# A change to a kernel

A Trainium2 kernel in raw Bass. Each change is traced through the code before it is run; then its result is given, and at the end why.

## The inputs

From the reference program:

~~~python
kernel_name = 'mk_flamingo_gated_d2_seqx_r4_995c9c'
~~~

The reference program's inputs, by name, type and shape:

~~~text
x: float32 [8, 256, 512]
ctx_2048: float32 [8, 256, 512]
g_xattn: float32 [2]
g_ffn: float32 [2]
L0_xattn_ssm_kernel: float32 [32, 512]
L0_xattn_D: float32 [32]
L0_ffn_w1: float32 [2048, 512]
L0_ffn_b1: float32 [2048]
L0_ffn_w2: float32 [512, 2048]
L0_ffn_b2: float32 [512]
L1_xattn_theta_w: float32 [128, 256]
L1_xattn_theta_b: float32 [128]
L1_xattn_phi_w: float32 [128, 256]
L1_xattn_phi_b: float32 [128]
L1_xattn_g_w: float32 [128, 256]
L1_xattn_g_b: float32 [128]
L1_xattn_ln_gamma: float32 [128, 512]
L1_xattn_ln_beta: float32 [128, 512]
L1_xattn_out_w: float32 [256, 128]
L1_xattn_out_b: float32 [256]
L1_ffn_w1: float32 [2048, 512]
L1_ffn_g1: float32 [512]
L1_ffn_w2: float32 [2048, 512]
L1_ffn_g2: float32 [512]
L1_ffn_w3: float32 [512, 2048]
L1_ffn_g3: float32 [2048]
~~~

## The kernel

This version passes the check below. Parts that the changes do not touch are left out, as marked.

~~~python
from contextlib import ExitStack, contextmanager
import concourse.bass as bass
from concourse import mybir
F32 = mybir.dt.float32
BF16 = mybir.dt.bfloat16
I16 = mybir.dt.int16
ALU = mybir.AluOpType
ACT = mybir.ActivationFunctionType
AX = mybir.AxisListType.X
RED = bass.bass_isa.ReduceOp
ds = bass.ds
P = 128
# ... lines 13 to 17 left out
class Steps:
    def __init__(self, eng, sem):
        self.eng, self.sem, self.base, self.k = eng, sem, 0, 0
    def done(self, ins):
        ins.then_inc(self.sem, 1)
        self.k += 1
    def wait(self):
        self.eng.wait_ge(self.sem, self.base + self.k)
    @contextmanager
    def loop(self, times, per):
        outer, before = self.base, self.k
        with self.eng.Fori(0, times) as i:
            self.base, self.k = outer + before + i * per, 0
            yield i
            assert self.k == per, (self.k, per)
        self.base, self.k = outer, before + times * per
def flamingo_gated_block(nc, x_d, ctx_d, g_xattn_d, g_ffn_d, ssm_d, D_d, fw1_d, fb1_d, fw2_d, fb2_d,
                         theta_w_d, theta_b_d, phi_w_d, phi_b_d, g_w_d, g_b_d, gamma_d, beta_d,
                         out_w_d, out_b_d, bw1_d, bg1_d, bw2_d, bg2_d, bw3_d, bg3_d, out_d):
    NB, DM, L = x_d.shape
    HEADS = ssm_d.shape[0]
    HD = DM // HEADS
    FF = fw1_d.shape[0]
    NT = NB * DM // P
    TB = DM // P
    LB = L // P
    FT = FF // P
    G = 4
    NG = NT // G
    HT = P // HD
    LAT = theta_w_d.shape[0]
    ROWS = LB * NB
    PAIRS = HD * 4 + HD // 2
    NPAD = P
    KLEN = NPAD + L
# ... lines 53 to 56 left out
    with ExitStack() as ctx:
        def sb(name, shape, dt=F32):
            return ctx.enter_context(nc.sbuf_tensor(name, shape, dt))
        def sem(name):
            return ctx.enter_context(nc.semaphore(name))
        KB = 256
        arena = sb("arena", [P, 176 * KB])
        def cut(kib, words, dt=F32):
            a = arena[:, int(kib * KB):int(kib * KB) + words]
            return a if dt == F32 else a.bitcast(dt)
        turn = sb("turn", [P, 16 * KB])
        x_res = cut(0, NT * L).rearrange("p (t l) -> p t l", t=NT)
        ctxT = cut(32, ROWS * DM).rearrange("p (r c) -> p r c", r=ROWS)
# ... lines 70 to 76 stand in the diff
        at += 2 * ROWS * 12 * 4 / 1024
        qdup = cut(at, 2 * ROWS * 16).rearrange("p (s r i) -> p s r i", s=2, r=ROWS)
        at += 2 * ROWS * 16 * 4 / 1024
        assert at <= 130
        hid = cut(0, NG * FT * L).rearrange("p (q f n) -> p q f n", q=NG, f=FT)
        order2 = [(q + 2) % NG for q in range(NG)]
        gated = cut(96, P)
# ... lines 84 to 86 left out
        fw1T = cut(144, 4096, BF16).rearrange("p (k f) -> p k f", k=LB)
# ... lines 88 to 109 left out
        hqi = cut(96, 1024, I16)
        hqb = cut(100, 1024, BF16)
        hqT = cut(104, 1024, BF16).rearrange("p (f n) -> p f n", f=FT)
        g12 = cut(164, 2 * L).rearrange("p (j n) -> p j n", j=2)
# ... lines 114 to 120 stand in the diff
        w2i = turn[:, 2048:3072].bitcast(I16)
        w2b = turn[:, 3072:4096].bitcast(BF16)
        hqi2 = turn[:, 0:2048].bitcast(I16).rearrange("p (s n) -> p s n", s=2)
        tmp2 = turn[:, 2048:2048 + 2 * L].rearrange("p (s n) -> p s n", s=2)
        tmp3 = tmp2
        identf = sb("identf", [P, P])
        identb = sb("identb", [P, P], BF16)
        mean_w = sb("mean_w", [P, P])
        mhalf = sb("mhalf", [P, G])
        eps_ln = sb("eps_ln", [P, G])
# ... lines 131 to 138 stand in the diff
        iw1 = sb("iw1", [P, FT])
        sw2 = sb("sw2", [P, LB])
        iw2 = sb("iw2", [P, LB])
# ... lines 142 to 145 left out
        mv2 = sb("mv2", [P, 2, G, 2])
        ve = sb("ve", [P, G])
        rstd2 = sb("rstd2", [P, 2, G])
# ... lines 149 to 164 left out
        gamma = late[:, 1024:1536]
        beta = late[:, 1536:2048]
# ... lines 167 to 173 stand in the diff
        asum = sb("asum", [P, 3, FT // 2])
        scol = sb("scol", [P, 3])
        smean = sb("smean", [P, 3])
        inv_s = sb("inv_s", [P, 3])
# ... lines 178 to 183 left out
        ps = ctx.enter_context(nc.psum_tensor("ps", [P, 8, 512], F32))
# ... lines 185 to 195 stand in the diff
        bsum_ready bsum_all binv_ready bw_in bw_ready btot_ready ath_ready
# ... lines 197 to 200 left out
        sil_done h_done sq_done r5_ready hg_done qs3_ready hqi3_ready hqb_ready hT_tr hT_out dn_done fin_done
# ... lines 202 to 208 stand in the diff
        toep_in = [sem(f"toep_in{s}") for s in range(2)]
        x_in = [sem(f"x_in{g}") for g in range(NG)]
        c_in = [sem(f"c_in{g}") for g in range(NG)]
        block = ctx.enter_context(nc.Block())
# ... lines 213 to 274 stand in the diff
                x1_made(sp, G * g + G - 2)
                x1_made(sp, G * g + G - 1)
                rows = slice(t, t + TB * (G - 1) + 1, TB)
                sp.dma_start(x1_d[:, rows, :], x_res[:, rows, :]).then_inc(S["x1_saved"], 16)
            sp.wait_ge(S["x1_saved"], 16 * NG)
            for c in range(1, LB):
                if c == 1:
                    sp.wait_ge(S["xqb_ready"], NG)
                else:
                    sp.wait_ge(S["w2_used"], c - 1)
                sp.dma_start(raw2[c % 2], w2c[c]).then_inc(w2_in[c % 2], 16)
            for g in range(NG):
# ... lines 287 to 289 left out
                sp.dma_start(x_res[:, G * g:G * g + G, :], x1_d[:, G * g:G * g + G, :]).then_inc(x1_back[g], 16)
# ... lines 291 to 304 left out
            def turned(dst, w, n):
                rows = tern_d[w].rearrange("(f k) -> f k", k=L if w < 2 else FF)
                src = rows[n * L:(n + 1) * L, :] if w < 2 else rows[:, n * L:(n + 1) * L]
                sp.dma_start_transpose(dst.bitcast(I16), src).then_inc(S["bw_in"], 16)
# ... lines 309 to 315 left out
            sp.dma_start(g3, bcast_rows(bg3_d, FF)).then_inc(S["gs_in"], 16)
            sp.dma_start(g12[:, 0, :], bcast_rows(bg1_d, L)).then_inc(S["gs_in"], 16)
            sp.dma_start(g12[:, 1, :], bcast_rows(bg2_d, L)).then_inc(S["gs_in"], 16)
            with sp.Fori(0, NT) as t:
                sp.wait_ge(S["fin_done"], t + 2)
                sp.dma_start(out_rows[:, ds(t, 1), :], x_res[:, ds(t, 1), :]).then_inc(S["stored"], 16)
            sp.wait_ge(S["stored"], 16 * NT)
        @block.gpsimd
# ... lines 324 to 330 stand in the diff
            pool.memset(mhalf[:, :], -0.5).then_inc(S["consts_set"], 1)
            pool.memset(eps_ln[:, :], LN_EPS).then_inc(S["consts_set"], 1)
            pool.memset(neg1[:, :], -1.0).then_inc(S["consts_set"], 1)
            for n, value in ((1, 1.0), (2, RMS_EPS)):
                pool.memset(rms_w[:, n:n + 1], value).then_inc(S["consts_set"], 1)
# ... lines 336 to 340 left out
            def rsqrt(dst, var, eps, tmp, ready):
                n = dst.shape[1]
                po.done(pool.tensor_tensor(tmp, var, eps[:, 0:n], ALU.add))
                po.wait()
                pool.tensor_tensor(dst, tmp, mhalf[:, 0:n], ALU.pow).then_inc(ready, 1)
            def norm_scales(g, ready, stats, used):
                u = g % 2
                pool.wait_ge(stats, G * g + G)
                po.done(pool.tensor_tensor(ve[:, :], mv2[:, u, :, 1], eps_ln[:, :], ALU.add))
                if g >= 1:
                    pool.wait_ge(ready, g)
                if g >= 2:
                    pool.wait_ge(used, G * (g - 1))
                po.done(pool.tensor_tensor(nmean[:, :], mv2[:, u, :, 0], neg1[:, :], ALU.mult))
                po.wait()
# ... lines 356 to 370 stand in the diff
                dst = kv[:, u].rearrange("p b (r n) -> p (b r) n", n=PAIRS)
                a = cdup[:, u, :, 0:8].unsqueeze(2).to_broadcast([P, ROWS, 4, 8])
                shifted = bass.AP(cdup.tensor, cdup[:, u].offset, [list(cdup.ap[0]), [12, ROWS], [1, 4], [1, 8]])
                pool.tensor_tensor(dst[:, :, 0:32].rearrange("p r (d i) -> p r d i", d=4), a, shifted, ALU.mult)
                pool.tensor_tensor(dst[:, :, 32:36], cdup[:, u, :, 0:4], cdup[:, u, :, 4:8],
                                   ALU.mult).then_inc(S["kv_ready"], 1)
            def add_halves(h, u):
                pool.wait_ge(S["prod_done"], h + 3)
                x = half[u]
                po.done(pool.tensor_tensor(x[:, :, 0:16], x[:, :, 0:16], x[:, :, 16:32], ALU.add))
# ... lines 381 to 389 stand in the diff
                for u in range(2):
                    add_halves(2 * i + u, u)
                    pairs(2 * i + u + 3, 1 - u)
            add_halves(HEADS - 4, 0)
            pairs(HEADS - 1, 1)
            for h in range(HEADS - 3, HEADS):
# ... lines 396 to 402 stand in the diff
                        pool.wait_ge(S["x1_out"], n + 1)
                        pool.tensor_tensor(x_res[:, order1[n], :], tmp1[:, pool_adds.index(n), :], x_res[:, order1[n], :],
                                           ALU.add).then_inc(S["x1_pool"], 1)
                norm_scales(g, S["rs1"], S["st1"], S["xn1_ready"])
            pool.wait_ge(S["amax_ready"], 1)
            pool.partition_all_reduce(amg[:, 0:1], am1[:, 0:1], P, RED.max).then_inc(S["amax_all"], 1)
            pool.wait_ge(S["xq_tr"], NG)
            for c in range(LB):
                pool.wait_ge(S["w2_used"], c + 1)
                if c >= 1:
                    pool.wait_ge(S["w2T_made"], c)
                pool.tensor_scalar(w2b, w2i, 1.0, 0.0, ALU.mult, ALU.add).then_inc(S["w2b_ready"], 1)
# ... lines 415 to 474 left out
        def _(act):
            ac = Steps(act, S["act_steps"])
            act.nop().then_inc(S["gelu_done"], 4)
            def normalise_tile(dst, t, n, ready):
# ... lines 479 to 570 stand in the diff
                dst = tmp1[:, pool_adds.index(n), :] if n in pool_adds else x_res[:, order1[n], :]
                act.activation(dst, ps[:, n % 8, :], ACT.Copy,
                               accum_out=row_sum[:, n:n + 1] if n < G else None).then_inc(S["x1_out"], 1)
            def first_stats():
# ... lines 575 to 577 left out
                for j in range(G):
                    ac.done(act.activation(junk1[:, j, :], x_res[:, order1[j], :], ACT.Square, bias=neg_mean[:, j:j + 1],
                                           accum_out=sq_sum[:, j:j + 1]))
                act.activation(mv2[:, 0, :, 0], neg_mean[:, :], ACT.Copy, scale=-1.0)
                ac.wait()
                act.activation(mv2[:, 0, :, 1], sq_sum[:, :], ACT.Copy, scale=1.0 / L).then_inc(S["st1"], G)
# ... lines 584 to 586 left out
                normalise_tile(xn1[:, order1[n], :], order1[n], n, S["xn1_ready"])
# ... lines 588 to 597 left out
            def quant_x(g):
# ... lines 599 to 601 left out
                act.activation(wqi[:, g % 2, 0:tiles * L], xn1[:, G * g:G * g + tiles, :].rearrange("p t l -> p (t l)"),
                               ACT.Copy, scale=isx[:, 0:1]).then_inc(S["xqi_ready"], 1)
            def gelu(r, q, tiles):
                for f in tiles:
                    act.wait_ge(S["mm1_done"], FT * r + f + 1)
# ... lines 607 to 613 stand in the diff
            first, second = range(FT // 2), range(FT // 2, FT)
# ... lines 615 to 618 left out
            def w2_quant(c):
                act.wait_ge(S["w2_scaled"], c + 1)
                if c >= 1:
                    act.wait_ge(S["w2b_ready"], c)
                act.activation(w2i, raw2[c % 2], ACT.Copy, scale=iw2[:, c:c + 1]).then_inc(S["w2_used"], 1)
            gelu(1, 3, range(12))
            act.wait_ge(S["xq_tr"], NG)
            w2_quant(0)
            gelu(1, 3, range(12, FT))
            act.wait_ge(S["x1_saved"], 16 * NG)
# ... lines 629 to 672 left out
            def exps(b, p):
                for k in range(4):
                    act.wait_ge(S["mx_ready"], 4 * b + k + 1)
                    act.activation(prob[:, p, k, :], ps[:, 3 + k, :], ACT.Exp, bias=nmx[:, k:k + 1],
                                   accum_out=rsum[:, k:k + 1]).then_inc(S["exp_done"], 1)
# ... lines 678 to 716 left out
            def silu(t, s, c):
                act.wait_ge(S["upa_done"], 4 * t + c + 1)
                act.activation(sil[:, c, :], ps[:, 3 + c % 2, :], ACT.Silu,
                               scale=q4[:, 11 + 2 * s:12 + 2 * s]).then_inc(S["sil_done"], 1)
            def h_quant(t, s):
                act.wait_ge(S["qs3_ready"], t + 1)
                for n in range(2):
                    act.activation(hqi[:, n * FF // 2:(n + 1) * FF // 2], hg[:, s, n * FF // 2:(n + 1) * FF // 2], ACT.Copy,
                                   scale=q4[:, 24:25]).then_inc(S["hqi3_ready"], 1)
# ... lines 726 to 730 left out
            def h_squares(t, s, n):
# ... lines 732 to 734 left out
                act.activation(junk[:, sl], hh[:, s, sl], ACT.Square, scale=FF ** -0.5,
                               accum_out=q4[:, 16 + n:17 + n]).then_inc(S["sq_done"], 1)
# ... lines 737 to 762 left out
        def _(pe):
            pe.nop().then_inc(S["y_ready"], 2)
            pe.wait_ge(S["consts_set"], 8)
            def weight_T(up, src, dst):
                for n in range(16):
                    kk, j = n // 4, n % 4
# ... lines 769 to 794 stand in the diff
                    if u % 2 == 0:
                        pe.wait_ge(toep_in[u // 2], 16 * i + 16)
                    pe.wait_ge(S["kv_ready"], h + 3)
                    pe.wait_ge(S["prod_done"], h + 1)
# ... lines 799 to 805 stand in the diff
                four_heads(i)
            pe.wait_ge(S["bsum_ready"], 1)
            pe.wait_ge(S["prod_done"], HEADS // 2 + 1)
            pe.matmul(ps[:, 0, NB * PAIRS:NB * PAIRS + 3], mean_w[:, :], scol[:, :], start=True, stop=True).then_inc(S["bsum_all"], 1)
# ... lines 810 to 821 stand in the diff
                    pe.wait_ge(S["o_done"], HEADS + 2)
# ... lines 823 to 827 left out
                for l in range(LB):
                    src = qT[:, l * NB + b, half * P:(half + 1) * P]
# ... lines 830 to 832 left out
            def rows_T(g):
# ... lines 834 to 836 left out
                dst = bank_bf(4 + 2 * (g % 2), 2)
# ... lines 838 to 840 left out
            def mm1(r, tiles):
                pe.wait_ge(S["xq_out"], r + 1)
                for f in tiles:
                    pe.wait_ge(S["gelu_done"], FT * r + f + 1)
                    for k in range(LB):
                        last = pe.matmul(ps[:, f % 4, :], fw1T[:, k, f * P:(f + 1) * P], xqT[:, k, ds(L * r, L)],
                                         start=(k == 0), stop=(k == LB - 1))
# ... lines 848 to 853 stand in the diff
            rows_T(3)
            mm1(1, range(FT // 2, FT))
            def w2_T(c, s):
                pe.wait_ge(S["w2b_ready"], c + 1)
                pe.wait_ge(S["w2T_out"], c + 1)
                weight_T(False, w2b, bank_bf(4 + 2 * s, 2)).then_inc(S["w2T_made"], 1)
            pe.wait_ge(S["xq_out"], NG)
# ... lines 861 to 866 left out
            pe.wait_ge(S["gelu_done"], NG * FT + 4)
# ... lines 868 to 1034 left out
        def _(v):
# ... lines 1036 to 1045 left out
            def stats(tiles, g, ready, used, made=None):
# ... lines 1047 to 1055 left out
                for j in range(len(tiles)):
                    v.bn_aggr(mv2[:, u, j, :], bn2[:, u, j, :]).then_inc(ready, 1)
            def q_copy(t):
# ... lines 1059 to 1102 stand in the diff
                pd, qd = prod[u], qdup[:, u]
                y = ps[:, 4 * u:4 * u + 4, 0:NB * PAIRS].rearrange("p l (b n) -> p l b n", n=PAIRS)
                v.wait_ge(S["y_ready"], h + 3)
                v.wait_ge(S["qd_ready"], h + 1)
                dv.done(v.tensor_tensor(spread(pd[:, :, 1:], [[32, ROWS], [9, 3], [1, 8]]), y[:, :, :, 8:32],
                                        spread(qd, [[16, ROWS], [0, 3], [1, 8]]), ALU.mult))
                v.tensor_tensor(spread(pd, [[32, ROWS], [9, 4]]), y[:, :, :, 32:36],
                                spread(qd[:, :, 4:], [[16, ROWS], [1, 4]]), ALU.mult)
                v.tensor_tensor(pd[:, :, 28:32], y[:, :, :, 32:36], spread(qd, [[16, ROWS], [1, 4]]), ALU.mult)
                dv.wait()
                dv.done(v.tensor_tensor(y[:, :, :, 0:32], y[:, :, :, 0:32],
                                        spread(qd, [[16, ROWS], [1, 4], [1, 8]]), ALU.mult))
# ... lines 1115 to 1127 stand in the diff
            dv.wait()
            dv.done(v.tensor_scalar(inv_s[:, :], smean[:, :], QUANT_EPS, None, ALU.add))
# ... lines 1130 to 1138 stand in the diff
                    dv.done(v.tensor_reduce(amax[:, n:n + 1], xn1[:, order1[n], :], AX, ALU.max, apply_absolute_value=True))
            for g in range(1, NG):
                stats([x_res[:, order1[G * g + j], :] for j in range(G)], g, S["st1"], S["rs1"],
# ... lines 1142 to 1193 left out
                v.tensor_copy(*w2T_place(c)).then_inc(S["w2T_out"], 1)
# ... lines 1195 to 1201 left out
            for n in range(7):
# ... lines 1203 to 1206 left out
                if n == 3:
                    dv.wait()
                    v.wait_ge(S["w2_scaled"], LB)
# ... lines 1210 to 1214 left out
            for f in range(G):
                v.wait_ge(S["gelu_done"], NG * FT - G + f + 1 + 4)
# ... lines 1217 to 1225 left out
            v.tensor_copy(hq[:, 0, 2:4, :].rearrange("p f n -> p (f n)"), hqi2[:, 0, 2 * L:4 * L])
# ... lines 1227 to 1233 stand in the diff
                for c in range(0 if q else 1, 4):
# ... lines 1235 to 1239 left out
            def to_residual(k):
                t = G * order2[k // G] + k % G
                v.wait_ge(S["xb_added"], k + 1)
                v.tensor_tensor(x_res[:, t, :], tmp2[:, k % 2, :], x_res[:, t, :], ALU.add).then_inc(S["x2_done"], 1)
# ... lines 1244 to 1318 left out
            def attn_end(b):
                for o in range(2):
                    row = ds(2 * b + o, 1)
# ... lines 1322 to 1489 left out
~~~

## The check

Each version is built for the chip and then run in the instruction-level simulator with its race detector on. The run must end, and the outputs must be finite and agree with the reference within bounds. A version can fail by a data race, a semaphore race, a deadlock, NaN or inf, wrong values, a read of memory that it has not written, or a refusal by the build. The simulator fills memory that was never written with NaN and refuses most reads of bytes that still belong to an earlier tile.

## Change 1, to the kernel above

~~~diff
--- before.py
+++ after.py
@@ -70,7 +70,6 @@
         xn1 = cut(32, NT * L).rearrange("p (t l) -> p t l", t=NT)
         qT = cut(64, ROWS * DM).rearrange("p (r c) -> p r c", r=ROWS)
         ctx_nat = cut(96, NT * L).rearrange("p (t l) -> p t l", t=NT)
-        raw = [cut(160, 2048), cut(168, 2048), cut(112, 2048), cut(120, 2048)]
         kv = cut(96, 2 * LB * NB * PAIRS).rearrange("p (s b n) -> p s b n", s=2, b=LB)
         at = 96 + 2 * LB * NB * PAIRS * 4 / 1024
         cdup = cut(at, 2 * ROWS * 12).rearrange("p (s r i) -> p s r i", s=2, r=ROWS)
@@ -114,7 +113,7 @@
         g3 = cut(168, 2048)
         wqi = turn[:, 0:2048].bitcast(I16).rearrange("p (s n) -> p s n", s=2)
         wqb = turn[:, 2048:4096].bitcast(BF16).rearrange("p (s n) -> p s n", s=2)
-        x0 = turn[:, 0:4 * L].rearrange("p (s l) -> p s l", s=4)
+        x0 = turn[:, 0:8 * L].rearrange("p (s l) -> p s l", s=8)
         toep = cut(130, 4 * L).rearrange("p (s l) -> p s l", s=4)
         prod, half = [[m.rearrange("p (r n) -> p r n", r=ROWS) for m in (turn[:, a:a + ROWS * 32], turn[:, a + 1024:a + 1024 + ROWS * 32])]
                       for a in (0, 2048)]
@@ -131,8 +130,9 @@
         rms_w = sb("rms_w", [P, 4])
         gates = sb("gates", [P, 4])
         tg = sb("tg", [P, 4])
-        crev = cut(138, 2 * L).rearrange("p (s l n) -> p s l n", s=2, l=LB)
+        b1n = cut(142, P)[0:FT, :]
         kpad = cut(132, KLEN)[0:HEADS, :]
+        kern = cut(138, L)[0:HEADS, :]
         dcol = sb("dcol", [HEADS, 1])
         b1 = sb("b1", [P, FT])
         sw1 = sb("sw1", [P, FT])
@@ -167,7 +167,7 @@
         raw2 = [late[:, :], turn[:, 0:2048]]
         tint = late[:, :].bitcast(I16).rearrange("p (s n) -> p s n", s=4)
         traw = [cut(160 + 4 * c, 2 * L) for c in range(4)]
-        TC = 3 * FF * L // (2 * P * L)
+        TC, WC = 3 * FF * L // (2 * P * L), FF * L // (2 * P * L)
         w3raw = cut(100, 8 * P).rearrange("p (n k) -> p n k", n=8)
         cols3 = sb("cols3", [P, 4])
         gbb = sb("gbb", [P, LAT])
@@ -185,11 +185,12 @@
         def bank_bf(b, n=1):
             return ps[:, b:b + n, :].rearrange("p b n -> p (b n)").bitcast(BF16)
         kpad_d = nc.dram_tensor("kpad_d", [HEADS, KLEN], F32, kind="Internal").ap()
+        w1_d = nc.dram_tensor("w1_d", [FF * L], I16, kind="Internal").ap()
         tern_d = nc.dram_tensor("tern_d", [3, FF * L], I16, kind="Internal").ap()
         x1_d = nc.dram_tensor("x1_d", [P, NT, L], F32, kind="Internal").ap()
         names = """consts_set ident_zeroed small_in gate_in k_in kz d_added k_stored
-        w2_scaled w2_used w2b_ready w2T_made w2T_out w_used sw_ready wqb_ready wT_made wT_out xn1_ready
-        c_rev c_tr c_out q_tr q_out st0 rs0 xn0_ready
+        w2_scaled w2_used w2b_ready w2T_made w2T_out sw_ready w1_in w1_ready b1_tr b1_out xn1_ready
+        c_tr c_out q_tr q_out_dve q_out_act st0 rs0 xn0_ready
         kv_ready y_ready cd_ready qd_ready prod_done o_done tern_used
         gated_made back_tr x1_out x1_pool b2_ready xb_added st1 rs1 x1_saved amax_ready amax_all sx_ready s1_ready xqi_ready xqb_ready xq_tr xq_out
         mm1_done gelu_done hmax_ready hmax_all sx2_ready hqi_ready hq_ready mm2_done a_out x2_done
@@ -202,7 +203,6 @@
         stored dve_steps pool_steps act_steps tanh_done swd_ready swb_made swb_out""".split()
         S = {n: sem(n) for n in names}
         x1_back = [sem(f"x1_back{g}") for g in range(NG)]
-        w_in = [sem(f"w_in{s}") for s in range(4)]
         w2_in = [sem(f"w2_in{s}") for s in range(2)]
         traw_in = [sem(f"traw_in{s}") for s in range(4)]
         tint_out = [sem(f"tint_out{s}") for s in range(4)]
@@ -213,62 +213,75 @@
         def bcast_rows(ap, n):
             return bass.AP(ap.tensor, ap.offset, [[0, P], [1, n]])
         order1 = [t for half in range(TB) for t in range(half, NT, TB)]
+        def sums_of(h):
+            return range(12 * h // 7, 12 * (h + 1) // 7) if h < 14 else ()
+        def w1_of(h):
+            return (h // 2,) if h % 2 and h < 2 * WC else ()
+        def values_of(h):
+            return range(12 * (h - 16) // 7, 12 * (h - 15) // 7) if 16 <= h < 30 else ()
+        stream = [item for h in range(HEADS) for item in
+                  [("sum", k) for k in sums_of(h)] + [("w1", n) for n in w1_of(h)] + [("value", k) for k in values_of(h)]]
+        place = {item: m for m, item in enumerate(stream)}
         pool_adds = [n for n in range(G, NT) if n % 2 == 1]
         def x1_made(eng, n):
             if n in pool_adds:
                 eng.wait_ge(S["x1_pool"], pool_adds.index(n) + 1)
             else:
                 eng.wait_ge(S["x1_out"], n + 1)
-        def w1T_place(c):
-            return fw1T[:, :, c * L:(c + 1) * L], bank_bf(2 * c, 2).rearrange("p (k n) -> p k n", k=LB)
         def w2T_place(c):
             return fw2T[:, :, c * P:(c + 1) * P], bank_bf(4 + 2 * (c % 2), 2).rearrange("p (f o) -> p f o", f=FT)
         @block.sync
         def _(sp):
+            sp.dma_start(kern, ssm_d).then_inc(S["k_in"], 16)
+            sp.dma_start(dcol[:, :], D_d.rearrange("(h o) -> h o", o=1)).then_inc(S["k_in"], 16)
             for g in range(NG):
                 sp.dma_start(x_res[:, G * g:G * g + G, :], x_rows[:, G * g:G * g + G, :]).then_inc(x_in[g], 16)
                 sp.dma_start(ctx_nat[:, G * g:G * g + G, :], ctx_rows[:, G * g:G * g + G, :]).then_inc(c_in[g], 16)
                 if g == 0:
-                    sp.dma_start(kpad[:, NPAD:KLEN], ssm_d).then_inc(S["k_in"], 16)
-                    sp.dma_start(dcol[:, :], D_d.rearrange("(h o) -> h o", o=1)).then_inc(S["k_in"], 16)
                     sp.dma_start(gates[:, 0:2], bcast_rows(g_xattn_d, 2)).then_inc(S["gate_in"], 16)
                     sp.dma_start(gates[:, 2:4], bcast_rows(g_ffn_d, 2)).then_inc(S["gate_in"], 16)
-            sp.wait_ge(S["d_added"], 1)
-            sp.dma_start(kpad_d, kpad[:, :]).then_inc(S["k_stored"], 16)
-            sp.dma_start(b1[:, :], fb1_d.rearrange("(f p) -> p f", p=P), allow_slow_non_contiguous=True).then_inc(S["small_in"], 16)
+            sp.dma_start(b1n, fb1_d.rearrange("(f p) -> f p", p=P)).then_inc(S["small_in"], 16)
             sp.dma_start(b2b[:, :], bcast_rows(fb2_d, L)).then_inc(S["small_in"], 16)
-            w1c = fw1_d.rearrange("(c j p) k -> c p j k", j=4, p=P)
             w2c = fw2_d.rearrange("(c p) f -> c p f", p=P)
-            for c in range(4):
-                if c >= 2:
-                    sp.wait_ge(S["c_rev"], G * (c + 1))
-                sp.dma_start(raw[c].rearrange("p (j k) -> p j k", j=4), w1c[c]).then_inc(w_in[c], 16)
+            def halves(m):
+                return m.rearrange("p (s k) -> p s k", s=2)
+            def w1_chunk(n):
+                return (fw1_d.rearrange("(n s p) k -> n p s k", s=2, p=P)[n],
+                        w1_d.rearrange("(n s p k) -> n p s k", s=2, p=P, k=L)[n], halves)
             def chunk(k):
                 w, n = k // 8, k % 8
                 if w < 2:
                     src = (bw1_d, bw2_d)[w].rearrange("(n s p) k -> n p s k", s=2, p=P)[n]
                     dst = tern_d[w].rearrange("(n s p k) -> n p s k", s=2, p=P, k=L)[n]
-                    return src, dst, lambda m: m.rearrange("p (s k) -> p s k", s=2)
+                    return src, dst, halves
                 src = bw3_d.rearrange("(r p) (c k) -> r c p k", p=P, c=2)[n // 2, n % 2]
                 dst = tern_d[2].rearrange("(r p c k) -> r c p k", p=P, c=2, k=2 * L)[n // 2, n % 2]
                 return src, dst, lambda m: m
-            def tern_load(m):
-                src, dst, split = chunk(m % TC)
+            def load(m):
+                kind, k = stream[m]
+                src, dst, split = (w1_chunk if kind == "w1" else chunk)(k)
                 sp.dma_start(split(traw[m % 4]), src).then_inc(traw_in[m % 4], 16)
-            def tern_store(k):
-                src, dst, split = chunk(k)
-                sp.dma_start(dst, split(tint[:, k % 4, :])).then_inc(tint_out[k % 4], 16)
+            def store(n):
+                src, dst, split = w1_chunk(n) if n < WC else chunk(n - WC)
+                sp.dma_start(dst, split(tint[:, n % 4, :])).then_inc(tint_out[n % 4], 16)
             for m in range(4):
-                sp.wait_ge(S["w_used"], m // 2 + 1)
-                tern_load(m)
-            for m in range(2 * TC):
+                load(m)
+            for m, (kind, k) in enumerate(stream):
+                if kind == "value" and k == 4:
+                    for c in range(4):
+                        sp.wait_ge(tint_out[c], 16 * WC // 4)
+                    for n in range(4):
+                        sp.dma_start_transpose(fw1T[:, :, n * L:(n + 1) * L].bitcast(I16),
+                                               w1_d.rearrange("(f k) -> f k", k=L)[n * L:(n + 1) * L, :]).then_inc(S["w1_in"], 16)
                 sp.wait_ge(S["tern_used"], m + 1)
-                if m >= TC:
-                    tern_store(m - TC)
-                if m + 4 < 2 * TC:
-                    tern_load(m + 4)
+                if kind == "w1":
+                    store(k)
+                if kind == "value":
+                    store(WC + k)
+                if m + 4 < len(stream):
+                    load(m + 4)
             for c in range(4):
-                sp.wait_ge(tint_out[c], 16 * TC // 4)
+                sp.wait_ge(tint_out[c], 16 * (WC + TC) // 4)
             sp.dma_start(raw2[0], w2c[0]).then_inc(w2_in[0], 16)
             for g in range(NG):
                 t = order1[G * g]
@@ -324,7 +337,7 @@
         def _(pool):
             po = Steps(pool, S["pool_steps"])
             pool.nop().then_inc(S["kv_ready"], 2)
-            pool.memset(kpad[:, 0:NPAD], 0.0).then_inc(S["kz"], 1)
+            pool.memset(kpad[:, L:KLEN], 0.0).then_inc(S["kz"], 1)
             pool.memset(identf[:, :], 0.0).then_inc(S["ident_zeroed"], 1)
             pool.memset(identb[:, :], 0.0).then_inc(S["ident_zeroed"], 1)
             pool.memset(mean_w[:, :], 1.0 / P).then_inc(S["consts_set"], 1)
@@ -356,15 +369,22 @@
                 po.done(pool.tensor_tensor(rstd2[:, u, :], ve[:, :], mhalf[:, :], ALU.pow))
                 po.wait()
                 pool.tensor_tensor(shift2[:, u, :], nmean[:, :], rstd2[:, u, :], ALU.mult).then_inc(ready, 1)
-            for t in range(NT):
-                if t % G == 0:
-                    norm_scales(t // G, S["rs0"], S["st0"], S["xn0_ready"])
-                    pool.wait_ge(c_in[t // G], 16)
-                if t >= 2:
-                    pool.wait_ge(S["c_tr"], t - 1)
-                row = ctx_nat[:, t, :]
-                backwards = bass.AP(row.tensor, row.offset + P - 1, [list(row.ap[0]), [P, LB], [-1, P]])
-                pool.tensor_scalar(crev[:, t % 2, :, :], backwards, 1.0, 0.0, ALU.mult, ALU.add).then_inc(S["c_rev"], 1)
+            for g in range(NG):
+                pool.wait_ge(S["st0"], G * g + G)
+                if g >= 1:
+                    pool.wait_ge(S["xn0_ready"], G * g)
+                po.done(pool.tensor_tensor(ve[:, :], mv2[:, g % 2, :, 1], eps_ln[:, :], ALU.add))
+                po.wait()
+                pool.tensor_tensor(rstd2[:, g % 2, :], ve[:, :], mhalf[:, :], ALU.pow).then_inc(S["rs0"], 1)
+                pool.wait_ge(S["rs0"], g + 1)
+                for j in range(G):
+                    t = G * g + j
+                    if t >= 8:
+                        pool.wait_ge(S["q_tr"], t - 7)
+                    row = x_res[:, t, :]
+                    backwards = bass.AP(row.tensor, row.offset + P - 1, [list(row.ap[0]), [P, LB], [-1, P]])
+                    pool.tensor_scalar(x0[:, t % 8, :].rearrange("p (l n) -> p l n", l=LB), backwards, mv2[:, g % 2, j, 0:1], rstd2[:, g % 2, j:j + 1],
+                                       ALU.subtract, ALU.mult).then_inc(S["xn0_ready"], 1)
             def pairs(h, u):
                 pool.wait_ge(S["cd_ready"], h + 1)
                 pool.wait_ge(S["y_ready"], h + 1)
@@ -381,9 +401,6 @@
                 po.wait()
                 pool.tensor_tensor(qT[:, :, ds(HD * h, HD)], x[:, :, 0:8], x[:, :, 8:16], ALU.add).then_inc(S["o_done"], 1)
             pairs(0, 0)
-            for c in range(2):
-                pool.wait_ge(S["w_used"], c + 1)
-                pool.tensor_scalar(wqb[:, c % 2, :], wqi[:, c % 2, :], 1.0, 0.0, ALU.mult, ALU.add).then_inc(S["wqb_ready"], 1)
             pairs(1, 1)
             pairs(2, 0)
             with po.loop(HEADS // 2 - 2, 2) as i:
@@ -396,7 +413,7 @@
                 add_halves(h, h % 2)
             pool.wait_ge(S["tanh_done"], 1)
             pool.wait_ge(S["y_ready"], HEADS + 1)
-            pool.tensor_tensor(gated, identf[:, :], tg[:, 0:1].to_broadcast([P, P]), ALU.mult).then_inc(S["gated_made"], 1)
+            pool.tensor_tensor(gated, bass.AP(identf[:, :].tensor, identf[:, :].offset + P - 1, [list(identf[:, :].ap[0]), [-1, P]]), tg[:, 0:1].to_broadcast([P, P]), ALU.mult).then_inc(S["gated_made"], 1)
             for g in range(NG):
                 for n in range(G * g, G * g + G):
                     if n in pool_adds:
@@ -479,92 +496,86 @@
                 g, j = n // G, n % G
                 act.activation(dst, x_res[:, t, :], ACT.Identity, scale=rstd2[:, g % 2, j:j + 1],
                                bias=shift2[:, g % 2, j:j + 1]).then_inc(ready, 1)
+            def channels(m, t):
+                b, half = t // 2, t % 2
+                return m[:, :, half * P:(half + 1) * P].rearrange("p (l b) c -> p l b c", b=NB)[:, :, b, :]
             def c_copy(t):
-                b, half = t // 2, t % 2
                 act.wait_ge(S["c_tr"], t + 1)
-                dst = ctxT[:, :, half * P:(half + 1) * P].rearrange("p (l b) c -> p l b c", b=NB)[:, :, b, :]
-                act.activation(dst, ps[:, 4 + t % 2, :].rearrange("p (l c) -> p l c", l=LB), ACT.Copy).then_inc(S["c_out"], 1)
-            for t in range(NT):
-                if t % G == 0:
-                    act.wait_ge(S["rs0"], t // G + 1)
-                if t >= 4:
-                    act.wait_ge(S["q_tr"], t - 3)
-                normalise_tile(x0[:, t % 4, :], t, t, S["xn0_ready"])
-                c_copy(t)
-            def quant(c):
-                act.wait_ge(S["sw_ready"], c + 1)
-                if c >= 2:
-                    act.wait_ge(S["wqb_ready"], c - 1)
-                for j in range(4):
-                    f = 4 * c + j
-                    last = act.activation(wqi[:, c % 2, j * L:(j + 1) * L], raw[c][:, j * L:(j + 1) * L],
-                                          ACT.Copy, scale=iw1[:, f:f + 1])
-                last.then_inc(S["w_used"], 1)
-            toeplitz = bass.AP(kpad_d.tensor, kpad_d.offset + NPAD - (P - 1), [[2 * KLEN, HEADS // 2], [1, P], [KLEN, 2], [1, L]])
+                act.activation(channels(ctxT, t), ps[:, t % 4, :].rearrange("p (l c) -> p l c", l=LB),
+                               ACT.Copy).then_inc(S["c_out"], 1)
+            def q_copy(t):
+                act.wait_ge(S["q_tr"], t + 1)
+                act.activation(channels(qT, t), ps[:, 4 + t % 4, :].rearrange("p (l c) -> p l c", l=LB),
+                               ACT.Copy).then_inc(S["q_out_act"], 1)
+            toeplitz = bass.AP(kpad_d.tensor, kpad_d.offset, [[2 * KLEN, HEADS // 2], [1, P], [KLEN, 2], [1, L]])
             def toep_load(r, s):
                 act.dma_start(toep[:, 2 * s:2 * s + 2, :],
-                              toeplitz[ds(r, 1)].rearrange("a p h l -> (a p) h l")).then_inc(toep_in[s], 16)
+                              toeplitz[r]).then_inc(toep_in[s], 16)
+            act.wait_ge(S["d_added"], 1)
+            act.dma_start(kpad_d, kpad[:, :]).then_inc(S["k_stored"], 16)
             act.wait_ge(S["gate_in"], 32)
             act.activation(tg[:, :], gates[:, :], ACT.Tanh).then_inc(S["tanh_done"], 1)
-            act.wait_ge(S["k_stored"], 16)
-            toep_load(0, 0)
-            toep_load(1, 1)
-            act.wait_ge(S["c_out"], NT)
+            for g in range(NG):
+                for t in range(G * g, G * g + G):
+                    c_copy(t)
+                if g == 0:
+                    act.wait_ge(S["k_stored"], 16)
+                    toep_load(0, 0)
+                    toep_load(1, 1)
+                for t in range(G * g + 1, G * g + G, 2):
+                    if g < NG - 1:
+                        q_copy(t)
             def repeat_c(h, u):
                 act.wait_ge(S["kv_ready"], h + 1)
                 csr = ctxT[:, :, ds(HD * h, HD)]
                 act.activation(cdup[:, u, :, 0:8], csr, ACT.Copy)
                 act.activation(cdup[:, u, :, 8:12], csr[:, :, 0:4], ACT.Copy).then_inc(S["cd_ready"], 1)
             repeat_c(0, 0)
-            act.wait_ge(S["q_tr"], NT)
-            for c in range(4):
-                quant(c)
+            for t in range(NT - 3, NT, 2):
+                q_copy(t)
             repeat_c(1, 1)
-            act.wait_ge(S["q_out"], NT)
+            act.wait_ge(S["q_out_dve"], NT // 2)
+            act.wait_ge(S["q_out_act"], NT // 2)
             def repeat_q(h, u):
                 act.wait_ge(S["prod_done"], h + 1)
                 act.activation(qdup[:, u].rearrange("p r (d i) -> p r d i", d=2),
                                qT[:, :, ds(HD * h, HD)].unsqueeze(2).to_broadcast([P, ROWS, 2, 8]),
                                ACT.Copy).then_inc(S["qd_ready"], 1)
-            def magnitudes(k, n):
-                act.wait_ge(traw_in[n], 16 * (k + 1))
-                col = asum.rearrange("p w r -> p (w r)")[:, ds(4 * k + n, 1)]
-                act.activation(traw[n], traw[n], ACT.Abs, accum_out=col).then_inc(S["tern_used"], 1)
+            def arrived(item):
+                m = place[item]
+                act.wait_ge(traw_in[m % 4], 16 * (m // 4 + 1))
+                return traw[m % 4]
+            def magnitudes(k):
+                raw = arrived(("sum", k))
+                act.activation(raw, raw, ACT.Abs, accum_out=asum.rearrange("p w r -> p (w r)")[:, k:k + 1]).then_inc(S["tern_used"], 1)
+            def w1_quant(n):
+                raw = arrived(("w1", n))
+                act.wait_ge(S["sw_ready"], n + 1)
+                if n >= 4:
+                    act.wait_ge(tint_out[n % 4], 16 * (n // 4))
+                for j in range(2):
+                    last = act.activation(tint[:, n % 4, j * L:(j + 1) * L], raw[:, j * L:(j + 1) * L], ACT.Copy,
+                                          scale=iw1[:, 2 * n + j:2 * n + j + 1])
+                last.then_inc(S["tern_used"], 1)
             def ternary(k):
-                w, n = k // 8, k % 4
-                act.wait_ge(traw_in[n], 16 * (TC // 4 + k // 4 + 1))
-                if k >= 4:
-                    act.wait_ge(tint_out[n], 16 * (k // 4))
-                act.activation(tint[:, n, :], traw[n], ACT.Tanh, scale=inv_s[:, w:w + 1]).then_inc(S["tern_used"], 1)
-            def two_heads(i, steps, slot):
-                for u in range(2):
-                    repeat_q(2 * i + u + 1, 1 - u)
-                    repeat_c(2 * i + u + 2, u)
-                    if u and slot is not None:
-                        act.wait_ge(S["y_ready"], 2 * i + 4)
-                        toep_load(i + 2, slot)
-                    steps(u)
-            act.wait_ge(S["w_used"], 4)
+                raw, n = arrived(("value", k)), WC + k
+                act.wait_ge(tint_out[n % 4], 16 * (n // 4))
+                act.activation(tint[:, n % 4, :], raw, ACT.Tanh, scale=inv_s[:, k // 8:k // 8 + 1]).then_inc(S["tern_used"], 1)
             repeat_q(0, 0)
-            def sums(i):
-                def steps(u):
-                    for n in range(2 * u, 2 * u + 2):
-                        magnitudes(i, n)
-                return steps
-            def values(i):
-                def steps(u):
-                    for k in range(12 * (2 * i + u - 16) // 7, 12 * (2 * i + u - 15) // 7):
-                        if k == 0:
-                            act.wait_ge(S["binv_ready"], 1)
-                        ternary(k)
-                return steps
-            with act.Fori(0, 3) as i:
-                for v2 in range(2):
-                    two_heads(2 * i + v2, sums(2 * i + v2), v2)
-            for i in range(6, 8):
-                two_heads(i, lambda u: None, i % 2)
-            for i in range(8, 15):
-                two_heads(i, values(i), i % 2 if i < 14 else None)
+            for h in range(HEADS - 2):
+                repeat_q(h + 1, 1 - h % 2)
+                repeat_c(h + 2, h % 2)
+                if h % 2 and h < HEADS - 4:
+                    act.wait_ge(S["y_ready"], h + 3)
+                    toep_load(h // 2 + 2, h // 2 % 2)
+                for k in sums_of(h):
+                    magnitudes(k)
+                for n in w1_of(h):
+                    w1_quant(n)
+                if h == 16:
+                    act.wait_ge(S["binv_ready"], 1)
+                for k in values_of(h):
+                    ternary(k)
             repeat_q(HEADS - 1, 1)
             def x1_copy(n):
                 act.wait_ge(S["back_tr"], n + 1)
@@ -607,7 +618,7 @@
                     act.activation(hid[:, q, f, :], ps[:, f % 4, :],
                                    ACT.Gelu, bias=b1[:, f:f + 1], scale=s1[:, f:f + 1]).then_inc(S["gelu_done"], 1)
             act.wait_ge(S["sx_ready"], 1)
-            act.wait_ge(S["small_in"], 32)
+            act.wait_ge(S["b1_out"], 1)
             quant_x(0)
             quant_x(1)
             act.wait_ge(S["s1_ready"], 1)
@@ -769,26 +780,24 @@
                     at = j * L + kk * P if up else n * P
                     last = pe.transpose(dst[:, n * P:(n + 1) * P], src[:, at:at + P], identb[:, :])
                 return last
-            for t in range(NT):
-                pe.wait_ge(S["c_rev"], t + 1)
-                if t >= 2:
-                    pe.wait_ge(S["c_out"], t - 1)
-                for l in range(LB):
-                    last = pe.transpose(ps[:, 4 + t % 2, l * P:(l + 1) * P], crev[:, t % 2, l, :], identf[:, :])
-                last.then_inc(S["c_tr"], 1)
-                pe.wait_ge(S["xn0_ready"], t + 1)
-                if t >= 2:
-                    pe.wait_ge(S["q_out"], t - 1)
-                for l in range(LB):
-                    last = pe.transpose(ps[:, 6 + t % 2, l * P:(l + 1) * P], x0[:, t % 4, l * P:(l + 1) * P], identf[:, :])
-                last.then_inc(S["q_tr"], 1)
-            for c in range(4):
-                pe.wait_ge(S["wqb_ready"], c + 1)
-                if c == 2:
-                    pe.wait_ge(S["c_out"], NT)
-                    pe.wait_ge(S["q_out"], NT)
-                weight_T(True, wqb[:, c % 2, :], bank_bf(2 * c, 2)).then_inc(S["wT_made"], 1)
-            pe.wait_ge(S["wT_out"], 4)
+            for g in range(NG):
+                pe.wait_ge(c_in[g], 16)
+                for t in range(G * g, G * g + G):
+                    if t >= 4:
+                        pe.wait_ge(S["c_out"], t - 3)
+                    for l in range(LB):
+                        last = pe.transpose(ps[:, t % 4, l * P:(l + 1) * P], ctx_nat[:, t, l * P:(l + 1) * P], identf[:, :])
+                    last.then_inc(S["c_tr"], 1)
+                for t in range(G * g, G * g + G):
+                    pe.wait_ge(S["xn0_ready"], t + 1)
+                    if t >= 4:
+                        pe.wait_ge(S["q_out_act" if t % 2 else "q_out_dve"], t // 2 - 1)
+                    for l in range(LB):
+                        last = pe.transpose(ps[:, 4 + t % 4, l * P:(l + 1) * P], x0[:, t % 8, l * P:(l + 1) * P], identf[:, :])
+                    last.then_inc(S["q_tr"], 1)
+            pe.wait_ge(S["c_out"], NT)
+            pe.wait_ge(S["q_out_dve"], NT // 2)
+            pe.wait_ge(S["q_out_act"], NT // 2)
             def four_heads(i):
                 for u in range(4):
                     h, s = 4 * i + u, u % 2
@@ -799,7 +808,7 @@
                     for lo in range(LB):
                         for li in range(lo + 1):
                             last = pe.matmul(ps[:, 4 * s + lo, 0:NB * PAIRS],
-                                             toep[:, u, (lo - li) * P:(lo - li) * P + P],
+                                             toep[:, u, (LB - 1 - lo + li) * P:(LB - lo + li) * P],
                                              kv[:, s, li, :], start=(li == 0), stop=(li == lo))
                     last.then_inc(S["y_ready"], 1)
             with pe.Fori(0, HEADS // 8) as i:
@@ -810,12 +819,17 @@
             pe.wait_ge(S["binv_ready"], 1)
             with pe.Fori(0, HEADS // 8) as i:
                 four_heads(i + HEADS // 8)
+            pe.wait_ge(S["prod_done"], HEADS + 1)
+            pe.wait_ge(S["small_in"], 32)
+            pe.transpose(ps[:, 3, 0:FT], b1n, identf[0:FT, 0:FT]).then_inc(S["b1_tr"], 1)
             pe.wait_ge(S["gated_made"], 1)
             pe.wait_ge(S["o_done"], HEADS // 2 + 2)
             for n, t in enumerate(order1):
                 b, half = t // 2, t % 2
                 if n == 0:
                     pe.wait_ge(S["prod_done"], HEADS + 1)
+                if n == 3:
+                    pe.wait_ge(S["b1_out"], 1)
                 if n == 4:
                     pe.wait_ge(S["prod_done"], HEADS + 2)
                 if n == NT // 2:
@@ -848,6 +862,7 @@
                     last.then_inc(S["mm1_done"], 1)
             rows_T(0)
             rows_T(1)
+            pe.wait_ge(S["w1_ready"], 4)
             mm1(0, range(FT))
             mm1(1, range(FT // 2))
             rows_T(2)
@@ -1059,44 +1074,36 @@
                 b, half = t // 2, t % 2
                 v.wait_ge(S["q_tr"], t + 1)
                 dst = qT[:, :, half * P:(half + 1) * P].rearrange("p (l b) c -> p l b c", b=NB)[:, :, b, :]
-                v.tensor_copy(dst, ps[:, 6 + t % 2, :].rearrange("p (l c) -> p l c", l=LB)).then_inc(S["q_out"], 1)
+                v.tensor_copy(dst, ps[:, 4 + t % 4, :].rearrange("p (l c) -> p l c", l=LB)).then_inc(S["q_out_dve"], 1)
+            v.wait_ge(S["k_in"], 32)
+            v.wait_ge(S["kz"], 1)
+            dv.done(v.tensor_tensor(kern[:, 0:1], kern[:, 0:1], dcol[:, :], ALU.add))
+            dv.wait()
+            v.tensor_copy(kpad[:, 0:L], bass.AP(kern.tensor, kern.offset + L - 1, [list(kern.ap[0]), [-1, L]])).then_inc(S["d_added"], 1)
             for g in range(NG):
                 v.wait_ge(x_in[g], 16)
+                if g >= 2:
+                    v.wait_ge(S["xn0_ready"], G * (g - 1))
                 stats([x_res[:, G * g + j, :] for j in range(G)], g, S["st0"], S["rs0"])
-                if g == 0:
-                    v.wait_ge(S["k_in"], 32)
-                    v.wait_ge(S["kz"], 1)
-                    v.tensor_tensor(kpad[:, NPAD:NPAD + 1], kpad[:, NPAD:NPAD + 1], dcol[:, :], ALU.add).then_inc(S["d_added"], 1)
                 if g >= 1:
-                    for j in range(G):
-                        q_copy(G * (g - 1) + j)
-            for j in range(G):
-                q_copy(G * (NG - 1) + j)
+                    for t in range(G * (g - 1), G * g, 2):
+                        q_copy(t)
+            for t in range(NT - G, NT, 2):
+                q_copy(t)
             def scales(s, i, src, ready):
                 dv.done(v.tensor_reduce(s, src, AX, ALU.max, apply_absolute_value=True))
                 dv.wait()
                 dv.done(v.tensor_scalar(s, s, 1.0 / QMAX, QUANT_EPS, ALU.mult, ALU.max))
                 dv.wait()
                 v.reciprocal(i, s).then_inc(S[ready], 1)
-            def weights_out(c):
-                v.wait_ge(S["wT_made"], c + 1)
-                dst, src = w1T_place(c)
-                v.tensor_copy(dst, src).then_inc(S["wT_out"], 1)
-            for c in range(4):
-                v.wait_ge(w_in[c], 16)
-                scales(sw1[:, 4 * c:4 * c + 4], iw1[:, 4 * c:4 * c + 4], raw[c].rearrange("p (j k) -> p j k", j=4),
-                       "sw_ready")
-            def weights_widen(c):
-                v.wait_ge(S["w_used"], c + 1)
-                v.wait_ge(S["wqb_ready"], c)
-                v.wait_ge(S["wT_made"], c - 1)
-                v.tensor_copy(wqb[:, c % 2, :], wqi[:, c % 2, :]).then_inc(S["wqb_ready"], 1)
-            weights_widen(2)
-            weights_out(0)
-            weights_out(1)
-            weights_widen(3)
-            weights_out(2)
-            weights_out(3)
+            def w1_scales(n):
+                m = place["w1", n]
+                v.wait_ge(traw_in[m % 4], 16 * (m // 4 + 1))
+                scales(sw1[:, 2 * n:2 * n + 2], iw1[:, 2 * n:2 * n + 2], traw[m % 4].rearrange("p (j k) -> p j k", j=2), "sw_ready")
+            def w1_widen(c):
+                w = fw1T[:, :, c * L:(c + 1) * L]
+                v.wait_ge(S["w1_in"], 16 * 4)
+                v.tensor_copy(w, w.bitcast(I16)).then_inc(S["w1_ready"], 1)
             def spread(ap, dims):
                 return bass.AP(ap.tensor, ap.offset, [list(ap.ap[0])] + dims)
             def head(h, u):
@@ -1115,13 +1122,12 @@
                 dv.wait()
                 v.wait_ge(S["o_done"], h + 1)
                 v.tensor_tensor(half[u], y[:, :, :, 0:32], pd, ALU.add).then_inc(S["prod_done"], 1)
-            with dv.loop(6, 4) as i:
-                for u in range(2):
-                    head(2 * i + u, u)
-            for h in range(12, HEADS // 2 - 1):
+            for h in range(HEADS // 2 - 1):
                 head(h, h % 2)
+                if h % 2 == 0:
+                    w1_scales(h // 2)
                 if h == HEADS // 2 - 3:
-                    v.wait_ge(S["tern_used"], TC)
+                    v.wait_ge(S["tern_used"], place["sum", TC - 1] + 1)
                     v.tensor_reduce(scol[:, :], asum[:, :, :], AX, ALU.add).then_inc(S["bsum_ready"], 1)
             v.wait_ge(S["bsum_all"], 1)
             dv.done(v.tensor_scalar(smean[:, :], ps[:, 0, NB * PAIRS:NB * PAIRS + 3], P / (FF * L), None, ALU.mult))
@@ -1130,9 +1136,14 @@
             dv.wait()
             v.reciprocal(inv_s[:, :], inv_s[:, :]).then_inc(S["binv_ready"], 1)
             head(HEADS // 2 - 1, 1)
-            with dv.loop(HEADS // 4, 4) as i:
+            with dv.loop(HEADS // 4 - 2, 4) as i:
                 for u in range(2):
                     head(2 * i + HEADS // 2 + u, u)
+            for h in range(HEADS - 4, HEADS):
+                head(h, h % 2)
+                w1_widen(h - HEADS + 4)
+            v.wait_ge(S["b1_tr"], 1)
+            v.tensor_copy(b1[:, :], ps[:, 3, 0:FT]).then_inc(S["b1_out"], 1)
             def largest(g):
                 for n in range(G * g, G * g + G):
                     v.wait_ge(S["xn1_ready"], n + 1)
@@ -1227,7 +1238,6 @@
             v.wait_ge(S["hqi_ready"], 1)
             v.tensor_copy(hq[:, 0, 0:2, :].rearrange("p f n -> p (f n)"), hqi2[:, 0, 0:2 * L]).then_inc(S["hq_ready"], 1)
             v.wait_ge(S["swb_out"], 1)
-            v.wait_ge(S["small_in"], 32)
             v.tensor_scalar(sw2b[:, :], sw2b[:, :], sx[:, 1:2], tg[:, 2:3], ALU.mult, ALU.mult)
             v.tensor_scalar(b2b[:, :], b2b[:, :], tg[:, 2:3], None, ALU.mult).then_inc(S["b2_ready"], 1)
             def widen_h(q):
~~~

### Trace

**1. Hunks, in order.** Constants from shapes and the diff: P=128, L=512, LB=4, NT=16, G=NG=4, HEADS=32, HD=8, ROWS=32, PAIRS=36, FT=16, TC=24, WC=8.
- `raw` goes. `x0` grows to 8 slots of `turn`. `crev` goes; `b1n` (142 KiB) and `kern` (138 KiB) arrive.
- `w1_d` is a new DRAM buffer. Semaphore names are swapped and `w_in` is dropped.
- sync: one `stream` of sums, w1 chunks and values through `traw`/`tint`, plus transposing DMAs into `fw1T`.
- Pool: reversed normalisation into `x0`; w1 widening gone; `gated` uses a reversed identity.
- ACT: `c_copy`, `q_copy`, unrolled heads, `w1_quant`.
- PE: direct ctx transposes, banks 0-3 for c and 4-7 for q; new Toeplitz slice; `b1` transpose in bank 3.
- DVE: kernel reversal, half of the q copies, `w1_scales`, `w1_widen`, `b1` copy.

**2. Space and shapes.** `toep` is 130-138 KiB, `kern` 138-140, `b1n` 142-142.5, `fw1T` 144-160, `traw` 160-176. These do not overlap. `kpad` (132-134.5) lies under `toep`, but `toep_load` follows `act.wait_ge(S["k_stored"], 16)`. `x0` takes 4096 words, exactly `turn`. `prod`/`half` reuse those words only after `y_ready` from a real head, which PE issues after all q transposes.

**3. Is the reversed convolution still right?** `kpad[i] = kern[511-i]`, with zeros in 512..639. `toep[p,l] = kpad[p+l]`, maximum index 638 of 640. With d = lo-li the slice starts at (3-d)*128, so column j holds lag 128d+127-p-j. Natural c has input time p, so output row j is time 127-j. The q rows are reversed by `backwards`, and `gated` is `identf` with step -1, which turns the result back. D is added to `kern[:, 0:1]`, lag 0, followed by `dv.wait()` before the reversed copy. The visible arithmetic agrees; the lines of the back product itself are left out.

**4. Pool front.** Group g waits `st0` at 4g+4, writes `ve`, does `po.wait()`, writes `rstd2`, and waits `rs0` at g+1 before using it. Slot reuse at t=8 waits `q_tr` 1, at t=15 waits 8: tile t-8 has been read. DVE rewrites `mv2` at g=2 after `xn0_ready` 4, at g=3 after 8. Closed by those waits.

**5. PE/ACT/DVE front banks.** c tile 4 waits `c_out` 1; tile 15 waits 12. q tile 4 waits `q_out_dve` 1, tile 5 `q_out_act` 1, tile 15 `q_out_act` 6 (tiles 1..11). Each bank was copied out before rewrite. ACT copies q tiles 1 and 3 before c tile 4, and PE needs c_out 1 for that tile, already given. There is no cycle.

**6. What waits went with the removed ACT block?** The old code had `act.wait_ge(S["c_out"], NT)` before `repeat_c(0, 0)`, and `act.wait_ge(S["q_out"], NT)` before `repeat_q`. The second survives as `q_out_dve` and `q_out_act`. The first is gone from ACT; the surviving `pe.wait_ge(S["c_out"], NT)` is on PE.

For g=3 ACT runs `c_copy(12..15)`, the q loop is skipped by `if g < NG - 1`, and `repeat_c(0, 0)` is next. Its only wait is `act.wait_ge(S["kv_ready"], 1)`, already met by Pool's `pool.nop().then_inc(S["kv_ready"], 2)`. It reads `ctxT[:, :, ds(0, 8)]`, all 32 rows. Tiles with half 0 are the even ones; `c_copy(12)` and `c_copy(14)` write rows of b=6 and b=7, channels 0..127, which contain those bytes.

Does another chain order them? `c_copy(15)` waits `c_tr` 16; PE's transpose of tile 15 waited `c_out` 12, which proves copies 0..11 only. Copies 12 and 14 remain open. Queue order is not enough: the Trainium skill reports a same-engine read-after-write on the Vector engine reading stale data without a semaphore, including a ScalarE accumulator output used by the next op. One intervening op removed that effect on DVE, and `c_copy(15)` does stand between, but that is a timing observation, not an order. The code elsewhere puts a wait on such pairs on ACT itself: `ac.wait()` before `sq_sum` is read.

So the read of `ctxT` is ordered after neither `c_copy(12)` nor `c_copy(14)` by any printed wait.

**7. Stream and deadlock.** ACT's per-head order is sums, w1, values, matching `stream`. w1 chunks sit at m=3, 7, 12 for n=0, 1, 2. DVE after head 4 waits for load 12, which needs `tern_used` 9, i.e. sum 6 at ACT h=4. That needs `prod_done` 6 (head 3 done), already met. n=7 is m=31, needing item 27 (sum 21, h=12), while DVE stands after head 14. `place["sum", 23] + 1` is 30, reached at ACT h=13, whose `repeat_q(14)` needs only head 12. These waits make progress.

**8. `tint` and DRAM.** Value k=4 makes sync wait `tint_out[c]` 32. ACT already saw 32 before producing values 0..3, so a third store cannot stand in for a second. The final wait is 16*32/4 = 128 per slot, eight stores. The four transposes share the sync queue, and `w1_widen` waits for all 64. mm1 waits `w1_ready` 4.

**9. `b1` and step counts.** The transpose into bank 3 waits `prod_done` 33 (head 30 read) and `small_in` 32; n=3 waits `b1_out`. DVE's dropped `small_in` wait is covered through `b1_tr`. The six-trip `dv.loop` covers heads 16..27 at 4 steps per trip, and 28..31 are unrolled. Nothing fails here.

**10. Weighing.** Memory, arithmetic, stream counts and banks close on printed lines. One hole remains: `repeat_c(0, 0)` reads `ctxT` bytes from `c_copy(12)` and `c_copy(14)` with no semaphore between them, after removal of the `c_out` wait. The missing edge exists on every schedule. The forecast is a data race on `ctxT` reported at that read; the remaining doubt is whether the detector counts ACT-to-ACT pairs.

Verdict before the run: it fails with a data race (chance of passing: 24 in 100).

### Result

The version failed with a data race.

~~~text
RaceCondition: Single-core race (core 0)
READ(arena) without proper synchronization with prior op WRITE(arena) which is Activation instruction #23, but this READ is only synchronized with Activation instructions through #20.
Prior Instruction I-794 : ACT Activation wait:S[c_tr]>=13 out=[dt.float32@arena_set+9728:[[45056, 128], [2048, 4], [1, 128]]] in=[dt.float32@ps_set:[[4096, 128], [1, 512]], 0, 1, 0] func=ActivationFunctionType.Copy  update:S[c_out]++1
Current Instruction I-802 : ACT Activation wait:S[kv_ready]>=1 out=[dt.float32@arena_set+26880:[[45056, 128], [12, 32], [1, 8]]] in=[dt.float32@arena_set+8192:[[45056, 128], [256, 32], [1, 8]], 0, 1, 0] func=ActivationFunctionType.Copy 
~~~

## Trying a fix

Step 6 found this fault. I-802 is `repeat_c(0, 0)`, reading `ctxT` at arena word 8192; I-794, `wait:S[c_tr]>=13`, is `c_copy(12)`, Activation #23, against the proven #20. A full `c_out` wait on ACT must return; it also covers `repeat_c(1, 1)` and all later heads.

~~~diff
--- before.py
+++ after.py
@@ -531,4 +531,5 @@
                 act.activation(cdup[:, u, :, 0:8], csr, ACT.Copy)
                 act.activation(cdup[:, u, :, 8:12], csr[:, :, 0:4], ACT.Copy).then_inc(S["cd_ready"], 1)
+            act.wait_ge(S["c_out"], NT)
             repeat_c(0, 0)
             for t in range(NT - 3, NT, 2):
~~~

All 16 `c_out` increments come from copies issued earlier on ACT, so the wait proves every write of `ctxT` and cannot be met by a later increment. PE needs no further ACT work to finish the c transposes: q tile 12 onward needs `q_out_act` at most 6, already given, so no cycle appears. `q_out_dve` and `q_out_act` already guard the like read of `qT`. The remaining risk is a hidden fault in the new stream, the weight transposes or left-out lines. Chance of passing: 84 in 100.

The patched version passed the check.

The run confirms that the restored wait closes the race; the patched version was not run on a chip. The patch cures the fault: ACT cannot read `ctxT` until all 16 of its copies have landed. It gives up no part of the change, only the freedom of `repeat_c(0, 0)` to start while copies 12 to 15 are still in flight.

## Why change 1 failed

The deciding rule is the message's: program order on ACT does not order a read after an earlier write; a wait or an explicit drain must prove that the write is complete. Before the change `act.wait_ge(S["c_out"], NT)` stood ahead of `repeat_c(0, 0)` and proved every copy.

Harm on a chip is not run and not settled: the Trainium skill's stale same-engine reads are of the next op, and other copies stand between `c_copy(12)` and this read.

The trace in hindsight. The forecast was right, and step 6 decided it: it noticed that a wait of ACT on its own copies had gone and counted how far the remaining chain reaches. The message names the first of the two copies that the step left open. The result settles step 10's doubt: the detector does count ACT-to-ACT pairs. Step 3 left the back product open because its lines are left out; the patched version, which differs only by the wait, settles that for the check. The counts of steps 7 and 8 hold when recounted. No second fault showed.

To carry over. When a rewrite removes a wait that an engine makes on its own semaphore, work out which of that engine's earlier writes its later reads can still be shown to follow, through its remaining waits and those of other engines. A bank-reuse wait such as `c_out` at t-3 leaves the last few copies unproven.
